# A change to a kernel

A Trainium2 kernel in raw Bass. Each change is traced through the code before it is run; then its result is given, and at the end why.

## The inputs

From the reference program:

~~~python
kernel_name = 'mk_cond_seq_d2_seqx_r8_9f6b7b'
~~~

The reference program's inputs, by name, type and shape:

~~~text
x: float32 [128, 32, 128]
cond_1024: float32 [128, 128]
L0_cond_Wqkv: float32 [128, 384]
L0_cond_bqkv: float32 [384]
L0_cond_Wproj: float32 [128, 128]
L0_cond_bproj: float32 [128]
L0_cond_W1: float32 [128, 512]
L0_cond_b1: float32 [512]
L0_cond_W2: float32 [512, 128]
L0_cond_b2: float32 [128]
L0_cond_Wt: float32 [128, 768]
L0_cond_bt: float32 [768]
L0_cond_g1: float32 [128]
L0_cond_be1: float32 [128]
L0_cond_g2: float32 [128]
L0_cond_be2: float32 [128]
L1_cond_norm1_w: float32 [128]
L1_cond_film1_w: float32 [128, 256]
L1_cond_film1_b: float32 [256]
L1_cond_q_w: float32 [128, 128]
L1_cond_q_b: float32 [128]
L1_cond_k_w: float32 [128, 128]
L1_cond_k_b: float32 [128]
L1_cond_v_w: float32 [128, 128]
L1_cond_v_b: float32 [128]
L1_cond_proj_w: float32 [128, 128]
L1_cond_proj_b: float32 [128]
L1_cond_norm2_w: float32 [128]
L1_cond_film2_w: float32 [128, 256]
L1_cond_film2_b: float32 [256]
L1_cond_mlp_w1: float32 [128, 512]
L1_cond_mlp_b1: float32 [512]
L1_cond_mlp_w2: float32 [512, 128]
L1_cond_mlp_b2: float32 [128]
~~~

## The kernel

This version passes the check below. Parts that the changes do not touch are left out, as marked.

~~~python
from contextlib import ExitStack
import concourse.bass as bass
from concourse import mybir
F32 = mybir.dt.float32
ALU = mybir.AluOpType
ACT = mybir.ActivationFunctionType
AX_X = mybir.AxisListType.X
P = 128
D = 128
NB = 128
L = 32
H, HD = 16, 8
FF = 512
NC = FF // P
TB = P // L
NT = NB * L // P
TG = 4
NG = NT // TG
GB = TG * TB
GN = TG * P
HQ = 4
VW = HD + 1
OW = H * VW
SCALE0 = HD ** -0.5
SCALE1 = D ** -0.5
W_NAMES = [("Wt", 6 * D), ("film1", 2 * D), ("film2", 2 * D), ("Wproj", D), ("v1", D), ("proj1", D),
           ("Wqkv", 3 * D), ("W1_0", FF), ("W2_0", FF), ("q1", D), ("k1", D), ("W1_1", FF), ("W2_1", FF)]
W_AT, W_ALL = {}, 0
for _name, _n in W_NAMES:
    W_AT[_name] = (W_ALL, _n)
    W_ALL += _n
C_NAMES = [("bt", 6), ("g1", 1), ("be1", 1), ("g2", 1), ("be2", 1), ("bq", 1), ("bk", 1), ("bv", 1), ("b1_0", NC),
           ("n1", 1), ("n2", 1), ("f1b", 2), ("f2b", 2), ("q1b", 1), ("k1b", 1), ("v1b", 1), ("b1_1", NC)]
C_AT, C_ALL = {}, 0
for _name, _n in C_NAMES:
    C_AT[_name] = (C_ALL, _n)
    C_ALL += _n
R_NAMES = ["gate0", "gate1", "bproj0", "b2_0", "bproj1", "b2_1"]
def build(nc, x, cond, weights, columns, rows, out):
    with ExitStack() as ctx:
        def sb(name, shape):
            return ctx.enter_context(nc.sbuf_tensor(name, shape, F32))
        def sem(name):
            return ctx.enter_context(nc.semaphore(name))
        gates_d = nc.dram_tensor("gates_scratch", [TB, 2, NT, D], F32, kind="Internal").ap()
        values_d = nc.dram_tensor("values_scratch", [2, P, TG * OW], F32, kind="Internal").ap()
        X = sb("X", [P, NT, D])
        gate = sb("gate", [P, 2, NT, D])
        W = sb("W", [P, W_ALL])
# ... lines 50 to 53 left out
        A, B = sb("A", [D, 4 * NB]), sb("B", [D, 4 * NB])
# ... lines 55 to 61 left out
        v_sb, mk, rstd, shift = (sb(n, [P, 2, TG]) for n in ("v_sb", "mk", "rstd", "shift"))
# ... lines 63 to 65 left out
        Qs, Ks = sb("Qs", [P, 2, GN]), sb("Ks", [P, 2, GN])
        Vs = sb("Vs", [P, 2, TG * OW])
# ... lines 68 to 70 left out
        Sc = sb("Sc", [P, GN])
        Ss, St = sb("Ss", [P, 2, 2, GN]), sb("St", [P, GN])
        PT = sb("PT", [P, 2, GN])
        Ss1, St1 = sb("Ss1", [P, 2, P]), sb("St1", [P, 2, 2 * P])
        rden, On, OTs = sb("rden", [P, 2, 2 * H]), sb("On", [P, 2, GN]), sb("OTs", [P, 2, GN])
        xg, yG = sb("xg", [P, 2, GN]), sb("yG", [P, GN])
        max1, den1, rden1 = sb("max1", [P, TG]), sb("den1", [P, TG]), sb("rden1", [P, TG])
        ssq, squares = sb("ssq", [P, 2, TG]), sb("squares", [P, TG, D])
        gT = Kx
        bank = [ctx.enter_context(nc.psum_tensor(f"bank{i}", [P, 512], F32)) for i in range(8)]
        hT_ps, y_ps = bank[0], bank[1]
        x_in = [sem(f"x_in{i}") for i in range(5)]
        cond_in, col_in, row_in, wt_in, wrest_in, wmlp_in, wup_in = (sem(n) for n in ("cond_in", "col_in", "row_in", "wt_in", "wrest_in", "wmlp_in", "wup_in"))
        consts_ready, zeros_ready = sem("consts_ready"), sem("zeros_ready")
        exp_c, dve_pre = sem("exp_c"), sem("dve_pre")
        condT_ready, ct_ready = sem("condT_ready"), sem("ct_ready")
        film_ready, gate_ready, ab_ready = sem("film_ready"), sem("gate_ready"), sem("ab_ready")
        gates_stored = sem("gates_stored")
        gates_in = [sem(f"gates_in{i}") for i in range(2)]
        fold_ready, fold_copied, rows_ready = sem("fold_ready"), sem("fold_copied"), sem("rows_ready")
        stats_done, mv_done, v_ready, rstd_ready = sem("stats_done"), sem("mv_done"), sem("v_ready"), sem("rstd_ready")
        pool_chain, dve_chain = sem("pool_chain"), sem("dve_chain")
        xhat_ready, hT_ready, hA_ready, h_ready = (
            sem(n) for n in ("xhat_ready", "hT_ready", "hA_ready", "h_ready"))
        xg_ready, y_ready, y_used, x_updated = (
            sem(n) for n in ("xg_ready", "y_ready", "y_used", "x_updated"))
# ... lines 97 to 104 left out
        st_ready = [sem(f"st_ready{i}") for i in range(2)]
        pt_ready = [sem(f"pt_ready{i}") for i in range(2)]
        rden_ready, o_used, ot_ready, ot_moved = (sem(n) for n in ("rden_ready", "o_used", "ot_ready", "ot_moved"))
        qkv1_ready, qk1_moved, v1_moved, s1_ready, max1_ready, s1_used, p1_ready, den1_ready, rden1_ready, p1_scaled, pt1_ready, ssq_ready = (
            sem(n) for n in ("qkv1_ready", "qk1_moved", "v1_moved", "s1_ready", "max1_ready", "s1_used", "p1_ready", "den1_ready",
                             "rden1_ready", "p1_scaled", "pt1_ready", "ssq_ready"))
        u_ready, g_ready = sem("u_ready"), sem("g_ready")
        out_done = sem("out_done")
        def w(name, i=0, n=D):
            at = W_AT[name][0] + i * n
            return W[:, at:at + n]
        def c(name, i=0):
            at = C_AT[name][0] + i
            return col[:, at:at + 1]
        def r(name):
            return row[:, R_NAMES.index(name), :]
        def by_tile(ap):
            return ap.rearrange("p (t d) -> p t d", t=TG)
        def biases(phase):
            return r(["bproj0", "b2_0", "bproj1", "b2_1"][phase]).unsqueeze(1).broadcast_to([P, TG, D])
        def by_seq(ap):
            return ap.rearrange("p (b t) -> p b t", t=L)
        def over_keys(ap):
            return ap.unsqueeze(2).broadcast_to([P, TG, L])
        def wait(eng, s, n):
            if not isinstance(n, int) or n > 0:
                eng.wait_ge(s, n)
        def group_steps(eng, step, first=1, turns=3):
            for g in range(first):
                step(g, g % 2)
            with eng.Fori(0, turns) as i:
                step(i * 2 + first, first % 2)
                step(i * 2 + first + 1, (first + 1) % 2)
            for g in range(first + 2 * turns, NG):
                step(g, g % 2)
        def known(g, low, high):
            return not isinstance(g, int) or low <= g < high
        def x_group(gg):
            if isinstance(gg, int):
                g = gg % NG
                return slice(g * TG, (g + 1) * TG)
            return bass.ds(((gg) % NG) * TG, TG)
        def x_tile(gg, t):
            if isinstance(gg, int):
                return slice((gg % NG) * TG + t, (gg % NG) * TG + t + 1)
            return bass.ds((gg % NG) * TG + t, 1)
        def seqs(gg):
            if isinstance(gg, int):
                return slice(gg * GB, (gg + 1) * GB)
            return bass.ds(gg * GB, GB)
        def of_half(half):
            return range(half * GB // 2, (half + 1) * GB // 2)
        def in_turns(half):
            return [b + TB * t for b in range(half * GB // 2, half * GB // 2 + TB) for t in range(2)]
        def odd(b):
            return b // TB % 2
        def rows_at(b, a):
            return L * ((a + 2 * odd(b)) % HQ)
        def at_v(b, n):
            return (b % TB * TG + b // TB) * HQ * VW + n * VW
        def ot_bank(g):
            return {NG - 2: bank[1], NG - 1: bank[7]}.get(g, bank[3]) if isinstance(g, int) else bank[3]
        def one(gg):
            return slice(gg, gg + 1) if isinstance(gg, int) else bass.ds(gg, 1)
        block = ctx.enter_context(nc.Block())
        @block.sync
        def _(sp):
# ... lines 172 to 180 left out
            def spread_k(g, p):
                sp.wait_ge(k_moved, g + 1)
                sp.wait_ge(s_ready, 2 * g - 2)
                for r in range(HQ):
                    sp.dma_start(Kx[r:P:HQ, p, r, :], Ks[r:P:HQ, p, :]).then_inc(k_spread[p], 16)
            def spread_v(g, p):
# ... lines 187 to 189 left out
                sp.wait_ge(v_stored[p], 16 * (g // 2 + 1))
                wait(sp, pv_done, 2 * g - 2)
                src = values_d[p].rearrange("(q m) (r f) -> r m q f", q=TB, r=HQ)
                for r in range(HQ):
                    sp.dma_start(Vx[L * r:L * (r + 1), p, r, :].rearrange("m (q f) -> m q f", q=TB),
                                 src[r]).then_inc(v_spread[p], 16)
            def spread_gates(i, n, pieces):
                size = NT // pieces
                tiles = slice(n * size, (n + 1) * size)
                wait(sp, gates_in[i], 16 * TB * n)
                for b in range(TB):
                    sp.dma_start(gate[L * b:L * (b + 1), i, tiles, :].rearrange("p t d -> p (t d)"),
                                 gates_d[b:b + 1, i, tiles, :].rearrange("o t d -> o (t d)")
                                 .broadcast_to([L, size * D])).then_inc(gates_in[i], 16)
            sp.wait_ge(gate_ready, 1)
            for b in range(TB):
                sp.dma_start(gates_d[b].rearrange("i t d -> t i d"),
                             gate_b[b:NB:TB, :].rearrange("t (i d) -> t i d", i=2)).then_inc(gates_stored, 16)
            sp.wait_ge(zeros_ready, 1)
            spread_v(0, 0)
            sp.wait_ge(gates_stored, 16 * TB)
            spread_gates(0, 0, NG)
            for g in range(1, NG):
# ... lines 213 to 233 left out
        def _(pool):
# ... lines 235 to 239 left out
            def power(gg, p, skipped=0):
                pool.wait_ge(v_ready, gg + 1)
                wait(pool, xhat_ready, gg - 1)
                pool.tensor_tensor(rstd[:, p, :], v_sb[:, p, :], minus_half[:, :], ALU.pow).then_inc(pool_chain, 1)
                pool.wait_ge(pool_chain, gg + 2 - skipped)
                pool.tensor_tensor(shift[:, p, :], mk[:, p, :], rstd[:, p, :], ALU.mult).then_inc(rstd_ready, 1)
            def add_shift(gg, p, phase=0, g=-1):
                pool.wait_ge(hA_ready, gg + 1)
                if phase == 0:
                    wait(pool, v0_ready, g + 1)
                elif phase == 2:
                    pool.wait_ge(qkv1_ready, 3 * (g + 1))
                else:
                    pool.wait_ge(u_ready, NC * ((phase // 2) * NG + g + 1))
                pool.tensor_tensor(by_seq(h[:, p, :]), by_seq(hA[:, p, :]),
                                   B[:, seqs(gg)].unsqueeze(2).broadcast_to([P, GB, L]), ALU.add).then_inc(h_ready, 1)
            def subtract_max(g, half):
                hh = 2 * g + half
                pool.wait_ge(smax_ready[1], hh + 1)
                wait(pool, st_ready[1], hh - 1)
                pool.tensor_tensor(by_seq(Ss[:, half, 1, :]), by_seq(Sc[:, :]),
                                   smax[:, 1, :].unsqueeze(2).broadcast_to([P, TB * HQ, L]),
                                   ALU.subtract).then_inc(s_shifted[1], 1)
            def keep(phase, g, p):
                gg = phase * NG + g
                wait(pool, x_updated, gg)
                pool.tensor_tensor(by_tile(xg[:, p, :]), X[:, x_group(g), :], biases(phase), ALU.add).then_inc(xg_ready, 1)
            def add_gated(phase, g):
                gg = phase * NG + g
                pool.wait_ge(y_used, gg + 2)
                at = x_group(g) if isinstance(g, int) else bass.ds((gg + NG) % NG * TG, TG)
                pool.tensor_tensor(by_tile(yG[:, :]), by_tile(yG[:, :]), gate[:, phase, at, :], ALU.mult).then_inc(xg_ready, 1)
                pool.wait_ge(xg_ready, gg + 1)
                pool.tensor_tensor(X[:, at, :], X[:, at, :], by_tile(yG[:, :]), ALU.add).then_inc(x_updated, 1)
# ... lines 274 to 282 left out
            def attention0(g, p):
# ... lines 284 to 290 left out
                if known(g, 0, NG - 1):
                    subtract_max(g + 1, 0)
                if not first:
                    pool.wait_ge(gates_in[0], 16 * TB * g)
                    add_gated(0, g - 1)
            def scale_rows(gg, p):
                pool.wait_ge(rstd_ready, gg + 1)
                if isinstance(gg, int) and gg == 2 * NG + 3:
                    pool.wait_ge(hT_ready, gg)
                else:
                    pool.wait_ge(hT_ready, gg - 1)
                at = x_group(gg % NG) if isinstance(gg, int) else bass.ds(gg % NG * TG, TG)
                pool.tensor_tensor(by_tile(xhat[:, p, :]), X[:, at, :],
                                   rstd[:, p, :].unsqueeze(2).broadcast_to([P, TG, D]), ALU.mult).then_inc(xhat_ready, 1)
            def power1(gg, p):
                pool.wait_ge(v_ready, gg + 1)
                wait(pool, xhat_ready, gg - 1)
                pool.tensor_tensor(rstd[:, p, :], v_sb[:, p, :], minus_half[:, :], ALU.pow).then_inc(rstd_ready, 1)
            def attention1(g, p):
                power1(2 * NG + g + 3, 1 - p)
                scale_rows(2 * NG + g + 3, 1 - p)
                add_shift(2 * NG + g + 2, p, 2, g)
                if isinstance(g, int) and g == 0:
                    add_gated(1, 7)
                keep(2, g, p)
            def mlp(phase):
                def step(g, p):
                    gg = phase * NG + g
                    first = isinstance(g, int) and g == 0
                    if phase == 1 and first:
                        power(gg + 3, 1 - p)
                        add_shift(gg + 2, p, phase, g)
                        pool.wait_ge(gates_in[0], 16 * TB * NG)
                        add_gated(0, 7)
                        return
                    if phase == 1 or known(g, 0, 6):
                        add_shift(gg + 2, p, phase, g)
                    if phase == 1:
                        power(gg + 3, 1 - p)
                    elif known(g, 0, 5):
                        power(gg + 3, 1 - p, NG)
                    if phase == 1:
                        if p == 1:
                            pool.wait_ge(gates_in[1], 8 * TB * (g + 1))
                        add_gated(1, g - 1)
                    else:
                        keep(phase, g, p)
                return step
# ... lines 339 to 343 left out
        def _(dve):
            links = [0]
            def link(ins):
                links[0] += 1
                ins.then_inc(dve_pre, 1)
                dve.wait_ge(dve_pre, links[0])
# ... lines 350 to 353 left out
            dve.memset(kind[:, 2, 0:2 * NG], 1e-5)
            dve.memset(kind[:, 2, 2 * NG:], 1e-6)
            dve.memset(mv[:, :, :], 1e-5)
            link(dve.memset(Vs[:, :, :], 1.0))
            dve.wait_ge(consts_ready, 1)
            link(dve.tensor_reduce(r_mask[:, :], ident[:, :].rearrange("p (n r) -> p r n", r=HQ), AX_X, ALU.add))
            def row_stats(gg, tiles=range(TG)):
                for t in tiles:
                    last = dve.bn_stats(stats[:, t, :], X[:, x_tile(gg, t), :])
                if tiles[-1] == TG - 1:
                    last.then_inc(stats_done, 1)
# ... lines 365 to 380 left out
            def modulate(gg, p, stats_of=None):
                if stats_of is not None:
                    dve.wait_ge(stats_done, stats_of + 1)
                dve.wait_ge(hT_ready, gg + 1)
                wait(dve, h_ready, gg - 1)
                dve.tensor_tensor(by_seq(hA[:, p, :]), by_seq(hT_ps[:, :]),
                                  A[:, seqs(gg)].unsqueeze(2).broadcast_to([P, GB, L]), ALU.mult).then_inc(hA_ready, 1)
            def update(phase, g, p):
                gg = phase * NG + g
                dve.wait_ge(y_ready, gg + 1)
                if phase < 2:
                    dve.wait_ge(x_updated, gg + 1)
                    dve.tensor_tensor(by_tile(yG[:, :]), by_tile(y_ps[:, :]), biases(phase), ALU.add).then_inc(y_used, 1)
                else:
                    dve.wait_ge(xg_ready, gg + 1)
                    dve.tensor_tensor(X[:, x_group(g), :], by_tile(y_ps[:, :]), by_tile(xg[:, p, :]),
                                      ALU.add).then_inc(x_updated, 1)
            def row_max(g, half, odd):
                hh = 2 * g + half
                if odd:
                    dve.wait_ge(s_copied, hh + 1)
                else:
                    dve.wait_ge(s_ready, hh + 1)
                dve.tensor_reduce(smax[:, odd, :], by_seq(Sc[:, :] if odd else bank[4][:, :]), AX_X,
                                  ALU.max).then_inc(smax_ready[odd], 1)
            def subtract_max(g, half):
                hh = 2 * g + half
                dve.wait_ge(smax_ready[0], hh + 1)
                wait(dve, st_ready[0], hh - 1)
                dve.tensor_tensor(by_seq(Ss[:, half, 0, :]), by_seq(bank[4][:, :]),
                                  smax[:, 0, :].unsqueeze(2).broadcast_to([P, TB * HQ, L]),
                                  ALU.subtract).then_inc(s_shifted[0], 1)
            def turn(g, half):
                hh = 2 * g + half
                dve.wait_ge(s_shifted[0], hh + 1)
                wait(dve, pt_ready[0], hh)
                dve.transpose(St[:, :], Ss[:, half, 0, :]).then_inc(st_ready[0], 1)
            def shift_scores(g, half):
                row_max(g, half, 0)
                subtract_max(g, half)
                row_max(g, half, 1)
                turn(g, half)
            def place_k(g):
                dve.wait_ge(k_moved, g + 1)
                for r in (0, 1):
                    last = dve.tensor_scalar(Kx[:, g, r, :], Ks[:, g, :], r_mask[:, r:r + 1], None, ALU.mult)
                last.then_inc(k_placed, 1)
# ... lines 428 to 436 left out
            def softmax1(g, p):
                dve.wait_ge(s1_ready, g + 1)
                dve.tensor_reduce(max1[:, :], by_seq(bank[7][:, 0:P]), AX_X, ALU.max).then_inc(max1_ready, 1)
                dve.wait_ge(max1_ready, g + 1)
                dve.tensor_tensor(by_seq(Ss1[:, p, :]), by_seq(bank[7][:, 0:P]), over_keys(max1[:, :]),
                                  ALU.subtract).then_inc(s1_used, 1)
            def normalise1(g, p):
                dve.wait_ge(p1_ready, g + 1)
                dve.tensor_reduce(den1[:, :], by_seq(St1[:, p, 0:P]), AX_X, ALU.add).then_inc(den1_ready, 1)
                dve.wait_ge(den1_ready, g + 1)
                dve.reciprocal(rden1[:, :], den1[:, :]).then_inc(rden1_ready, 1)
                dve.wait_ge(rden1_ready, g + 1)
                dve.tensor_tensor(by_seq(St1[:, p, P:2 * P]), by_seq(St1[:, p, 0:P]), over_keys(rden1[:, :]),
                                  ALU.mult).then_inc(p1_scaled, 1)
                dve.wait_ge(p1_scaled, g + 1)
                if known(g, 2, NG):
                    dve.wait_ge(y_ready, 2 * NG + g - 1)
                dve.transpose(PT[:, p, 0:P], St1[:, p, P:2 * P]).then_inc(pt1_ready, 1)
            def move_v1(g, p):
                dve.wait_ge(qkv1_ready, 3 * g + 3)
                if known(g, 2, NG):
                    dve.wait_ge(y_ready, 2 * NG + g - 1)
                dve.tensor_copy(Vs[:, p, 0:GN], bank[4][:, :]).then_inc(v1_moved, 1)
            def mean_square(gg, p):
                dve.wait_ge(ssq_ready, gg - 2 * NG - 2)
                wait(dve, rstd_ready, gg - 1)
                dve.tensor_scalar(v_sb[:, p, :], ssq[:, p, :], 1.0 / D, 1e-6, ALU.mult, ALU.add).then_inc(v_ready, 1)
            def first_stats(gg):
                dve.wait_ge(x_in[gg], 16)
                row_stats(gg)
                dve.wait_ge(stats_done, gg + 1)
                aggregate(gg, gg % 2, True)
# ... lines 469 to 541 left out
            def mlp(phase):
                def step(g, p):
                    gg = phase * NG + g
                    skipped = 0 if phase == 1 else NG
                    if isinstance(g, int) and g == 0:
                        if phase == 1:
                            normalise(7, 1, 1)
                        else:
                            softmax1(7, 1)
                            update(2, 6, 0)
                            normalise1(7, 1)
                    first = isinstance(g, int) and g == 0
                    if first and phase == 1:
                        modulate(gg + 2, p)
                        update(0, 7, 1)
                        return
                    if phase < 3 or known(g, 0, 5):
                        row_stats(gg + 3)
                    if first:
                        dve.wait_ge(stats_done, gg + 4 - skipped)
                        aggregate(gg + 3, 1 - p, False, skipped)
                        modulate(gg + 2, p)
                    elif phase < 3 or known(g, 0, 5):
                        modulate(gg + 2, p, gg + 3 - skipped)
                        aggregate(gg + 3, 1 - p, False, skipped)
                    elif g < 6:
                        modulate(gg + 2, p)
                    if first and phase == 3:
                        update(2, 7, 1)
                    elif not first:
                        update(phase, g - 1, 1 - p)
                return step
            def attention1(g, p):
                first = isinstance(g, int) and g == 0
                if not first:
                    softmax1(g - 1, 1 - p)
                if known(g, 2, NG):
                    update(2, g - 2, p)
                if not first:
                    normalise1(g - 1, 1 - p)
                move_v1(g, p)
                mean_square(2 * NG + g + 3, 1 - p)
                if first:
                    update(1, 7, 1)
                modulate(2 * NG + g + 2, p)
            group_steps(dve, attention0)
            group_steps(dve, mlp(1))
            group_steps(dve, attention1, first=2)
            group_steps(dve, mlp(3), turns=2)
            dve.wait_ge(xg_ready, 4 * NG)
            for half in range(2):
                dve.wait_ge(y_ready, 4 * NG + half)
                lo, hi = 2 * half, 2 * half + 2
                dve.tensor_tensor(X[:, NT - TG + lo:NT - TG + hi, :], by_tile(bank[6 + half][:, :])[:, lo:hi, :],
                                  by_tile(xg[:, 1, :])[:, lo:hi, :], ALU.add).then_inc(x_updated, 1)
        @block.scalar
        def _(act):
# ... lines 599 to 618 left out
            def move_q(g, p):
                act.wait_ge(q_ready, g + 1)
                act.activation(Qs[:, p, :], bank[2][:, :], ACT.Identity, bias=q_bias[:, :], scale=SCALE0).then_inc(q_moved, 1)
            def place_k(g):
                act.wait_ge(k_moved, g + 1)
                for r in (2, 3):
                    last = act.activation(Kx[:, g, r, :], Ks[:, g, :], ACT.Copy, scale=r_mask[:, r:r + 1])
                last.then_inc(k_placed, 1)
            def move_k(g, p):
                act.wait_ge(k_ready, g + 1)
                act.activation(Ks[:, p, :], bank[3][:, :], ACT.Identity, bias=c("bk")).then_inc(k_moved, 1)
            def move_v(g, p):
                act.wait_ge(v0_ready, g + 1)
                vs = Vs[:, p, :].rearrange("p (n w) -> p n w", w=VW)
                act.activation(vs[:, :, 0:HD], bank[2][:, :].rearrange("p (n d) -> p n d", d=HD),
                               ACT.Copy).then_inc(v_moved, 1)
            def copy_scores(g, half):
                act.wait_ge(s_ready, 2 * g + half + 1)
                wait(act, s_shifted[1], 2 * g + half)
                act.activation(Sc[:, :], bank[5][:, :], ACT.Copy).then_inc(s_copied, 1)
            def exps(g, half):
                hh = 2 * g + half
                for n, turned in enumerate((St, bank[7])):
                    act.wait_ge(st_ready[n], hh + 1)
                    if n == 0:
                        wait(act, pv_done, hh)
                    act.activation(PT[:, n, :], turned[:, :], ACT.Exp).then_inc(pt_ready[n], 1)
            def move_o(g, p):
                act.wait_ge(ot_ready, g + 1)
                act.activation(OTs[:, p, :], ot_bank(g)[:, :], ACT.Copy).then_inc(ot_moved, 1)
            def gelus(m, p, chunks=range(NC)):
                for n in chunks:
                    if not (isinstance(m, int) and m == 0 and n < 2):
                        act.wait_ge(u_ready, NC * m + n + 1)
                    bias = c("b1_0" if m_layer[0] == 0 else "b1_1", n)
                    act.activation(gT[:, p, n, :], bank[2 + n][:, :], ACT.Gelu, bias=bias).then_inc(g_ready, 1)
# ... lines 655 to 691 left out
            def mlp(phase):
                def step(g, p):
                    m_layer[0] = phase // 2
                    m = (phase // 2) * NG + g
                    first = isinstance(g, int) and g == 0
                    if first and phase == 3:
                        exps1(7, 1)
                    if first and phase == 1:
                        act.wait_ge(q_ready, NG + 1)
                        act.wait_ge(k_ready, NG + 1)
                    gelus(m, p)
                    if first and phase == 1:
                        move_o(7, 1)
                    if phase < 3 or not isinstance(g, int) or g < 5:
                        apply(phase * NG + g + 3, 1 - p)
                return step
            def exps1(g, p):
                act.wait_ge(s1_used, g + 1)
                if known(g, 2, NG):
                    act.wait_ge(pt1_ready, g - 1)
                act.activation(St1[:, p, 0:P], Ss1[:, p, :], ACT.Exp, scale=SCALE1).then_inc(p1_ready, 1)
            def sum_squares(gg, p, tiles):
                if tiles[0] == 0:
                    act.wait_ge(x_updated, gg - NG + 2)
                    act.wait_ge(v_ready, gg - 1)
                for t in tiles:
                    last = act.activation(squares[:, t, :], X[:, x_tile(gg, t), :], ACT.Square, accum_out=ssq[:, p, t:t + 1])
                if tiles[-1] == TG - 1:
                    last.then_inc(ssq_ready, 1)
            def move_qk1(g, p, which):
                act.wait_ge(qkv1_ready, 3 * g + which + 1)
                if which == 0:
                    act.activation(Qs[:, p, :], bank[2][:, :], ACT.Identity, bias=c("q1b")).then_inc(qk1_moved, 1)
                else:
                    act.activation(Ks[:, p, :], bank[3][:, :], ACT.Identity, bias=c("k1b")).then_inc(qk1_moved, 1)
            def attention1(g, p):
                first = isinstance(g, int) and g == 0
                if not first:
                    exps1(g - 1, 1 - p)
                sum_squares(2 * NG + g + 3, 1 - p, (0, 1))
                move_qk1(g, p, 0)
                move_qk1(g, p, 1)
                sum_squares(2 * NG + g + 3, 1 - p, (2, 3))
            group_steps(act, mlp(1))
            group_steps(act, attention1, first=2)
            group_steps(act, mlp(3), turns=2)
        @block.tensor
        def _(pe):
# ... lines 740 to 742 left out
            def rows_T(gg, p):
                pe.wait_ge(xhat_ready, gg + 1)
                wait(pe, hA_ready, gg)
                for t in range(TG):
                    last = pe.transpose(hT_ps[:, P * t:P * (t + 1)], xhat[:, p, P * t:P * (t + 1)], ident[:, :])
                last.then_inc(hT_ready, 1)
# ... lines 749 to 761 left out
            def up(phase, g, p, chunks=range(NC)):
                m = (phase // 2) * NG + g
                pe.wait_ge(h_ready, phase * NG + g + 1)
                for n in chunks:
                    wait(pe, g_ready, NC * (m - 1) + n + 1)
                    last = pe.matmul(bank[2 + n][:, :], w(f"W1_{phase // 2}", n), h[:, p, :], start=True, stop=True)
                    last.then_inc(u_ready, 3 if isinstance(m, int) and m == 0 and n == 2 else 1)
            def queries0(g, p):
                pe.wait_ge(h_ready, g + 1)
                wait(pe, v_moved, g)
                pe.matmul(bank[2][:, :], w("Wqkv", 0), h[:, p, :], start=True, stop=True).then_inc(q_ready, 1)
            def keys0(g, p):
                pe.wait_ge(h_ready, g + 1)
                if isinstance(g, int) and g < 3:
                    wait(pe, k_moved, g)
                else:
                    wait(pe, ot_moved, g - 2)
                pe.matmul(bank[3][:, :], w("Wqkv", 1), h[:, p, :], start=True, stop=True).then_inc(k_ready, 1)
# ... lines 780 to 916 left out
            def down(phase, g, p, y=(y_ps, y_ps)):
                gg, m = phase * NG + g, (phase // 2) * NG + g
                pe.wait_ge(g_ready, NC * (m + 1))
                if phase == 1:
                    pe.wait_ge(y_used, gg + 1)
                elif y[0] is y_ps:
                    pe.wait_ge(x_updated, gg + 1)
                for t in range(TG):
                    if y[0] is not y_ps and t == TG // 2:
                        last.then_inc(y_ready, 1)
                    for n in range(NC):
                        last = pe.matmul(y[t // 2][:, P * t:P * (t + 1)], gT[:, p, n, P * t:P * (t + 1)],
                                         w(f"W2_{phase // 2}", n), start=(n == 0), stop=(n == NC - 1))
                last.then_inc(y_ready, 1)
            def qkv1(g, p):
                pe.wait_ge(h_ready, 2 * NG + g + 1)
                wait(pe, qk1_moved, 2 * g)
                pe.matmul(bank[2][:, :], w("q1"), h[:, p, :], start=True, stop=True).then_inc(qkv1_ready, 1)
                pe.matmul(bank[3][:, :], w("k1"), h[:, p, :], start=True, stop=True).then_inc(qkv1_ready, 1)
                wait(pe, v1_moved, g)
                for t in range(TG):
                    last = pe.matmul(bank[4][:, P * t:P * (t + 1)], h[:, p, P * t:P * (t + 1)], wvp[:, :],
                                     start=True, stop=True)
                last.then_inc(qkv1_ready, 1)
            def scores1(g, p):
                pe.wait_ge(qk1_moved, 2 * g + 2)
                wait(pe, s1_used, g)
                for t in range(TG):
                    for b in range(TB):
                        at = slice(P * t + L * b, P * t + L * (b + 1))
                        last = pe.matmul(bank[7][L * b:L * (b + 1), L * t:L * (t + 1)], Qs[:, p, at], Ks[:, p, at],
                                         start=True, stop=True)
                last.then_inc(s1_ready, 1)
            def wait_values1(g):
                pe.wait_ge(pt1_ready, g + 1)
                pe.wait_ge(v1_moved, g + 1)
                if isinstance(g, int) and g == 0:
                    pe.wait_ge(y_used, 2 * NG + 1)
                else:
                    pe.wait_ge(x_updated, 2 * NG + g + 1)
# ... lines 957 to 960 left out
                        last = pe.matmul(y_ps[rows_of, P * t:P * (t + 1)], PT[rows_of, p, L * t:L * (t + 1)],
                                         Vs[rows_of, p, P * t:P * (t + 1)], start=True, stop=True)
                last.then_inc(y_ready, 1)
            def mlp(phase):
                def step(g, p):
                    gg = phase * NG + g
                    first = isinstance(g, int) and g == 0
                    if first and phase == 1:
                        rows_T(NG + 2, 0)
                        up(1, 1, 1, (0,))
                        output_T(7, 1)
                        up(1, 1, 1, (1,))
                        project0(7, 1)
                        up(1, 1, 1, (2, 3))
                        return
                    elif first:
                        pe.wait_ge(v1_moved, NG)
                        up(phase, g, p)
                    elif not (phase == 1 and isinstance(g, int) and g == 1):
                        up(phase, g, p)
                    if phase < 3 or not isinstance(g, int) or g < 6:
                        rows_T(gg + 2, p)
                    if not first:
                        down(phase, g - 1, 1 - p)
                    elif phase == 3:
                        wait_values1(7)
                        values1(1)
                return step
            def attention1(g, p):
                first = isinstance(g, int) and g == 0
                if first:
                    pe.wait_ge(g_ready, NC * NG)
                qkv1(g, p)
                if first:
                    down(1, 7, 1)
                rows_T(2 * NG + g + 2, p)
                if known(g, 1, NG):
                    wait_values1(g - 1)
                scores1(g, p)
                if known(g, 1, NG):
                    values1(1 - p)
# ... lines 1002 to 1005 left out
def kernel(x, cond_1024, L0_cond_Wqkv, L0_cond_bqkv, L0_cond_Wproj, L0_cond_bproj, L0_cond_W1, L0_cond_b1,
# ... lines 1007 to 1013 left out
    def heads(m, *order):
        return m.reshape(m.shape[:-1] + (HQ, HQ, HD)).transpose(*range(m.ndim - 1), *(m.ndim - 1 + n for n in order)).reshape(m.shape)
    def chunks(m):
        return m.reshape(-1, P, m.shape[-1]).swapaxes(0, 1).reshape(P, -1)
    wqkv = np.asarray(L0_cond_Wqkv).reshape(D, 3, D)
    bqkv = np.asarray(L0_cond_bqkv).reshape(3, D)
    bt = np.asarray(L0_cond_bt).reshape(6, D)
    ws = {"Wt": L0_cond_Wt, "film1": L1_cond_film1_w, "film2": L1_cond_film2_w, "Wproj": L0_cond_Wproj,
          "v1": L1_cond_v_w, "proj1": L1_cond_proj_w, "Wqkv": np.concatenate([heads(wqkv[:, 0], 0, 2, 1), heads(wqkv[:, 1], 0, 2, 1), heads(wqkv[:, 2], 1, 0, 2)], axis=1), "W1_0": L0_cond_W1,
          "W2_0": chunks(np.asarray(L0_cond_W2)), "q1": L1_cond_q_w, "k1": L1_cond_k_w, "W1_1": L1_cond_mlp_w1,
          "W2_1": chunks(np.asarray(L1_cond_mlp_w2))}
    cs = {"bt": bt, "g1": L0_cond_g1, "be1": L0_cond_be1, "g2": L0_cond_g2, "be2": L0_cond_be2, "bq": heads(bqkv[0], 0, 2, 1),
          "bk": heads(bqkv[1], 0, 2, 1), "bv": bqkv[2], "b1_0": L0_cond_b1, "n1": L1_cond_norm1_w, "n2": L1_cond_norm2_w,
          "f1b": L1_cond_film1_b, "f2b": L1_cond_film2_b, "q1b": L1_cond_q_b, "k1b": L1_cond_k_b, "v1b": L1_cond_v_b,
          "b1_1": L1_cond_mlp_b1}
    rs = {"gate0": bt[2], "gate1": bt[5], "bproj0": L0_cond_bproj, "b2_0": L0_cond_b2, "bproj1": L1_cond_proj_b,
          "b2_1": L1_cond_mlp_b2}
# ... lines 1031 to 1038 left out
    aps = [nc.dram_tensor(n, a.shape, mybir.dt.from_np(a.dtype), kind="ExternalInput").ap() for n, a in arrays.items()]
    out = nc.dram_tensor("out", (NB * L, D), F32, kind="ExternalOutput").ap()
# ... lines 1041 to 1044 left out
~~~

## The check

Each version is built for the chip and then run in the instruction-level simulator with its race detector on. The run must end, and the outputs must be finite and agree with the reference within bounds. A version can fail by a data race, a semaphore race, a deadlock, NaN or inf, wrong values, a read of memory that it has not written, or a refusal by the build. The simulator fills memory that was never written with NaN and refuses most reads of bytes that still belong to an earlier tile.

## Change 1, to the kernel above

~~~diff
--- before.py
+++ after.py
@@ -24,13 +24,13 @@
 SCALE0 = HD ** -0.5
 SCALE1 = D ** -0.5
 W_NAMES = [("Wt", 6 * D), ("film1", 2 * D), ("film2", 2 * D), ("Wproj", D), ("v1", D), ("proj1", D),
-           ("Wqkv", 3 * D), ("W1_0", FF), ("W2_0", FF), ("q1", D), ("k1", D), ("W1_1", FF), ("W2_1", FF)]
+           ("Wqkv", 3 * D), ("W1_0", FF), ("W2_0", FF), ("q1T", D), ("k1T", D + 1), ("W1_1", FF), ("W2_1", FF)]
 W_AT, W_ALL = {}, 0
 for _name, _n in W_NAMES:
     W_AT[_name] = (W_ALL, _n)
     W_ALL += _n
 C_NAMES = [("bt", 6), ("g1", 1), ("be1", 1), ("g2", 1), ("be2", 1), ("bq", 1), ("bk", 1), ("bv", 1), ("b1_0", NC),
-           ("n1", 1), ("n2", 1), ("f1b", 2), ("f2b", 2), ("q1b", 1), ("k1b", 1), ("v1b", 1), ("b1_1", NC)]
+           ("n1", 1), ("n2", 1), ("f1b", 2), ("f2b", 2), ("q1b", 1), ("v1b", 1), ("b1_1", NC)]
 C_AT, C_ALL = {}, 0
 for _name, _n in C_NAMES:
     C_AT[_name] = (C_ALL, _n)
@@ -71,14 +71,18 @@
         Sc = sb("Sc", [P, GN])
         Ss, St = sb("Ss", [P, 2, 2, GN]), sb("St", [P, GN])
         PT = sb("PT", [P, 2, GN])
-        Ss1, St1 = sb("Ss1", [P, 2, P]), sb("St1", [P, 2, 2 * P])
+        Ss1, Pn1 = sb("Ss1", [P, 2, P]), sb("Pn1", [P, 2, P])
         rden, On, OTs = sb("rden", [P, 2, 2 * H]), sb("On", [P, 2, GN]), sb("OTs", [P, 2, GN])
         xg, yG = sb("xg", [P, 2, GN]), sb("yG", [P, GN])
         max1, den1, rden1 = sb("max1", [P, TG]), sb("den1", [P, TG]), sb("rden1", [P, TG])
         ssq, squares = sb("ssq", [P, 2, TG]), sb("squares", [P, TG, D])
+        eps1 = sb("eps1", [P, 1])
+        wqk = sb("wqk", [D, D + 2])
         gT = Kx
         bank = [ctx.enter_context(nc.psum_tensor(f"bank{i}", [P, 512], F32)) for i in range(8)]
         hT_ps, y_ps = bank[0], bank[1]
+        def exp1_ps(p):
+            return bank[5 + p][:, 0:P]
         x_in = [sem(f"x_in{i}") for i in range(5)]
         cond_in, col_in, row_in, wt_in, wrest_in, wmlp_in, wup_in = (sem(n) for n in ("cond_in", "col_in", "row_in", "wt_in", "wrest_in", "wmlp_in", "wup_in"))
         consts_ready, zeros_ready = sem("consts_ready"), sem("zeros_ready")
@@ -88,6 +92,7 @@
         gates_stored = sem("gates_stored")
         gates_in = [sem(f"gates_in{i}") for i in range(2)]
         fold_ready, fold_copied, rows_ready = sem("fold_ready"), sem("fold_copied"), sem("rows_ready")
+        wqk_ready, wqk_copied = sem("wqk_ready"), sem("wqk_copied")
         stats_done, mv_done, v_ready, rstd_ready = sem("stats_done"), sem("mv_done"), sem("v_ready"), sem("rstd_ready")
         pool_chain, dve_chain = sem("pool_chain"), sem("dve_chain")
         xhat_ready, hT_ready, hA_ready, h_ready = (
@@ -105,8 +110,8 @@
         st_ready = [sem(f"st_ready{i}") for i in range(2)]
         pt_ready = [sem(f"pt_ready{i}") for i in range(2)]
         rden_ready, o_used, ot_ready, ot_moved = (sem(n) for n in ("rden_ready", "o_used", "ot_ready", "ot_moved"))
-        qkv1_ready, qk1_moved, v1_moved, s1_ready, max1_ready, s1_used, p1_ready, den1_ready, rden1_ready, p1_scaled, pt1_ready, ssq_ready = (
-            sem(n) for n in ("qkv1_ready", "qk1_moved", "v1_moved", "s1_ready", "max1_ready", "s1_used", "p1_ready", "den1_ready",
+        qv1_ready, q1_moved, v1_moved, s1_ready, max1_ready, s1_used, p1_ready, den1_ready, rden1_ready, p1_scaled, pt1_ready, ssq_ready = (
+            sem(n) for n in ("qv1_ready", "q1_moved", "v1_moved", "s1_ready", "max1_ready", "s1_used", "p1_ready", "den1_ready",
                              "rden1_ready", "p1_scaled", "pt1_ready", "ssq_ready"))
         u_ready, g_ready = sem("u_ready"), sem("g_ready")
         out_done = sem("out_done")
@@ -196,11 +201,10 @@
             def spread_gates(i, n, pieces):
                 size = NT // pieces
                 tiles = slice(n * size, (n + 1) * size)
-                wait(sp, gates_in[i], 16 * TB * n)
-                for b in range(TB):
-                    sp.dma_start(gate[L * b:L * (b + 1), i, tiles, :].rearrange("p t d -> p (t d)"),
-                                 gates_d[b:b + 1, i, tiles, :].rearrange("o t d -> o (t d)")
-                                 .broadcast_to([L, size * D])).then_inc(gates_in[i], 16)
+                wait(sp, gates_in[i], 16 * n)
+                sp.dma_start(gate[:, i, tiles, :].rearrange("(b m) t d -> b m (t d)", b=TB),
+                             gates_d[:, i, tiles, :].rearrange("b t d -> b (t d)").unsqueeze(1)
+                             .broadcast_to([TB, L, size * D])).then_inc(gates_in[i], 16)
             sp.wait_ge(gate_ready, 1)
             for b in range(TB):
                 sp.dma_start(gates_d[b].rearrange("i t d -> t i d"),
@@ -248,7 +252,7 @@
                 if phase == 0:
                     wait(pool, v0_ready, g + 1)
                 elif phase == 2:
-                    pool.wait_ge(qkv1_ready, 3 * (g + 1))
+                    pool.wait_ge(s1_ready, g + 1)
                 else:
                     pool.wait_ge(u_ready, NC * ((phase // 2) * NG + g + 1))
                 pool.tensor_tensor(by_seq(h[:, p, :]), by_seq(hA[:, p, :]),
@@ -291,7 +295,7 @@
                 if known(g, 0, NG - 1):
                     subtract_max(g + 1, 0)
                 if not first:
-                    pool.wait_ge(gates_in[0], 16 * TB * g)
+                    pool.wait_ge(gates_in[0], 16 * g)
                     add_gated(0, g - 1)
             def scale_rows(gg, p):
                 pool.wait_ge(rstd_ready, gg + 1)
@@ -312,7 +316,6 @@
                 add_shift(2 * NG + g + 2, p, 2, g)
                 if isinstance(g, int) and g == 0:
                     add_gated(1, 7)
-                keep(2, g, p)
             def mlp(phase):
                 def step(g, p):
                     gg = phase * NG + g
@@ -320,7 +323,7 @@
                     if phase == 1 and first:
                         power(gg + 3, 1 - p)
                         add_shift(gg + 2, p, phase, g)
-                        pool.wait_ge(gates_in[0], 16 * TB * NG)
+                        pool.wait_ge(gates_in[0], 16 * NG)
                         add_gated(0, 7)
                         return
                     if phase == 1 or known(g, 0, 6):
@@ -331,7 +334,7 @@
                         power(gg + 3, 1 - p, NG)
                     if phase == 1:
                         if p == 1:
-                            pool.wait_ge(gates_in[1], 8 * TB * (g + 1))
+                            pool.wait_ge(gates_in[1], 8 * (g + 1))
                         add_gated(1, g - 1)
                     else:
                         keep(phase, g, p)
@@ -354,6 +357,7 @@
             dve.memset(kind[:, 2, 0:2 * NG], 1e-5)
             dve.memset(kind[:, 2, 2 * NG:], 1e-6)
             dve.memset(mv[:, :, :], 1e-5)
+            dve.memset(eps1[:, :], 1e-6)
             link(dve.memset(Vs[:, :, :], 1.0))
             dve.wait_ge(consts_ready, 1)
             link(dve.tensor_reduce(r_mask[:, :], ident[:, :].rearrange("p (n r) -> p r n", r=HQ), AX_X, ALU.add))
@@ -391,8 +395,12 @@
                 if phase < 2:
                     dve.wait_ge(x_updated, gg + 1)
                     dve.tensor_tensor(by_tile(yG[:, :]), by_tile(y_ps[:, :]), biases(phase), ALU.add).then_inc(y_used, 1)
-                else:
-                    dve.wait_ge(xg_ready, gg + 1)
+                elif phase == 2:
+                    dve.wait_ge(x_updated, gg + 1)
+                    dve.tensor_tensor(X[:, x_group(g), :], by_tile(y_ps[:, :]), X[:, x_group(g), :],
+                                      ALU.add).then_inc(x_updated, 1)
+                else:
+                    dve.wait_ge(xg_ready, gg + 1 - NG)
                     dve.tensor_tensor(X[:, x_group(g), :], by_tile(y_ps[:, :]), by_tile(xg[:, p, :]),
                                       ALU.add).then_inc(x_updated, 1)
             def row_max(g, half, odd):
@@ -442,25 +450,21 @@
                                   ALU.subtract).then_inc(s1_used, 1)
             def normalise1(g, p):
                 dve.wait_ge(p1_ready, g + 1)
-                dve.tensor_reduce(den1[:, :], by_seq(St1[:, p, 0:P]), AX_X, ALU.add).then_inc(den1_ready, 1)
+                dve.tensor_reduce(den1[:, :], by_seq(exp1_ps(p)), AX_X, ALU.add).then_inc(den1_ready, 1)
                 dve.wait_ge(den1_ready, g + 1)
                 dve.reciprocal(rden1[:, :], den1[:, :]).then_inc(rden1_ready, 1)
                 dve.wait_ge(rden1_ready, g + 1)
-                dve.tensor_tensor(by_seq(St1[:, p, P:2 * P]), by_seq(St1[:, p, 0:P]), over_keys(rden1[:, :]),
+                dve.tensor_tensor(by_seq(Pn1[:, p, :]), by_seq(exp1_ps(p)), over_keys(rden1[:, :]),
                                   ALU.mult).then_inc(p1_scaled, 1)
                 dve.wait_ge(p1_scaled, g + 1)
                 if known(g, 2, NG):
                     dve.wait_ge(y_ready, 2 * NG + g - 1)
-                dve.transpose(PT[:, p, 0:P], St1[:, p, P:2 * P]).then_inc(pt1_ready, 1)
+                dve.transpose(PT[:, p, 0:P], Pn1[:, p, :]).then_inc(pt1_ready, 1)
             def move_v1(g, p):
-                dve.wait_ge(qkv1_ready, 3 * g + 3)
+                dve.wait_ge(qv1_ready, 2 * g + 2)
                 if known(g, 2, NG):
                     dve.wait_ge(y_ready, 2 * NG + g - 1)
-                dve.tensor_copy(Vs[:, p, 0:GN], bank[4][:, :]).then_inc(v1_moved, 1)
-            def mean_square(gg, p):
-                dve.wait_ge(ssq_ready, gg - 2 * NG - 2)
-                wait(dve, rstd_ready, gg - 1)
-                dve.tensor_scalar(v_sb[:, p, :], ssq[:, p, :], 1.0 / D, 1e-6, ALU.mult, ALU.add).then_inc(v_ready, 1)
+                dve.tensor_tensor(by_tile(Vs[:, p, 0:GN]), by_tile(bank[4][:, :]), biases(2), ALU.add).then_inc(v1_moved, 1)
             def first_stats(gg):
                 dve.wait_ge(x_in[gg], 16)
                 row_stats(gg)
@@ -554,6 +558,8 @@
                     if first and phase == 1:
                         modulate(gg + 2, p)
                         update(0, 7, 1)
+                        dve.wait_ge(wqk_ready, 1)
+                        dve.tensor_copy(wqk[:, :], bank[6][:, 0:D + 2]).then_inc(wqk_copied, 1)
                         return
                     if phase < 3 or known(g, 0, 5):
                         row_stats(gg + 3)
@@ -580,7 +586,6 @@
                 if not first:
                     normalise1(g - 1, 1 - p)
                 move_v1(g, p)
-                mean_square(2 * NG + g + 3, 1 - p)
                 if first:
                     update(1, 7, 1)
                 modulate(2 * NG + g + 2, p)
@@ -588,7 +593,7 @@
             group_steps(dve, mlp(1))
             group_steps(dve, attention1, first=2)
             group_steps(dve, mlp(3), turns=2)
-            dve.wait_ge(xg_ready, 4 * NG)
+            dve.wait_ge(xg_ready, 3 * NG)
             for half in range(2):
                 dve.wait_ge(y_ready, 4 * NG + half)
                 lo, hi = 2 * half, 2 * half + 2
@@ -709,30 +714,30 @@
                 act.wait_ge(s1_used, g + 1)
                 if known(g, 2, NG):
                     act.wait_ge(pt1_ready, g - 1)
-                act.activation(St1[:, p, 0:P], Ss1[:, p, :], ACT.Exp, scale=SCALE1).then_inc(p1_ready, 1)
+                act.activation(exp1_ps(p), Ss1[:, p, :], ACT.Exp, scale=SCALE1).then_inc(p1_ready, 1)
             def sum_squares(gg, p, tiles):
                 if tiles[0] == 0:
                     act.wait_ge(x_updated, gg - NG + 2)
-                    act.wait_ge(v_ready, gg - 1)
                 for t in tiles:
-                    last = act.activation(squares[:, t, :], X[:, x_tile(gg, t), :], ACT.Square, accum_out=ssq[:, p, t:t + 1])
+                    last = act.activation(squares[:, t, :], X[:, x_tile(gg, t), :], ACT.Square, scale=D ** -0.5,
+                                          accum_out=ssq[:, p, t:t + 1])
                 if tiles[-1] == TG - 1:
                     last.then_inc(ssq_ready, 1)
-            def move_qk1(g, p, which):
-                act.wait_ge(qkv1_ready, 3 * g + which + 1)
-                if which == 0:
-                    act.activation(Qs[:, p, :], bank[2][:, :], ACT.Identity, bias=c("q1b")).then_inc(qk1_moved, 1)
-                else:
-                    act.activation(Ks[:, p, :], bank[3][:, :], ACT.Identity, bias=c("k1b")).then_inc(qk1_moved, 1)
+                    act.wait_ge(ssq_ready, gg - 2 * NG - 2)
+                    act.wait_ge(rstd_ready, gg - 1)
+                    act.activation(v_sb[:, p, :], ssq[:, p, :], ACT.Identity, bias=eps1[:, :]).then_inc(v_ready, 1)
+            def move_q1(g, p):
+                act.wait_ge(qv1_ready, 2 * g + 1)
+                act.activation(Qs[:, p, :], bank[2][:, :], ACT.Identity, bias=wqk[:, D + 1:D + 2]).then_inc(q1_moved, 1)
             def attention1(g, p):
                 first = isinstance(g, int) and g == 0
                 if not first:
                     exps1(g - 1, 1 - p)
                 sum_squares(2 * NG + g + 3, 1 - p, (0, 1))
-                move_qk1(g, p, 0)
-                move_qk1(g, p, 1)
+                move_q1(g, p)
                 sum_squares(2 * NG + g + 3, 1 - p, (2, 3))
             group_steps(act, mlp(1))
+            act.wait_ge(wqk_copied, 1)
             group_steps(act, attention1, first=2)
             group_steps(act, mlp(3), turns=2)
         @block.tensor
@@ -928,24 +933,27 @@
                         last = pe.matmul(y[t // 2][:, P * t:P * (t + 1)], gT[:, p, n, P * t:P * (t + 1)],
                                          w(f"W2_{phase // 2}", n), start=(n == 0), stop=(n == NC - 1))
                 last.then_inc(y_ready, 1)
-            def qkv1(g, p):
+            def qv1(g, p):
                 pe.wait_ge(h_ready, 2 * NG + g + 1)
-                wait(pe, qk1_moved, 2 * g)
-                pe.matmul(bank[2][:, :], w("q1"), h[:, p, :], start=True, stop=True).then_inc(qkv1_ready, 1)
-                pe.matmul(bank[3][:, :], w("k1"), h[:, p, :], start=True, stop=True).then_inc(qkv1_ready, 1)
+                wait(pe, q1_moved, g)
+                pe.matmul(bank[2][:, :], wqk[:, 0:D], h[:, p, :], start=True, stop=True).then_inc(qv1_ready, 1)
                 wait(pe, v1_moved, g)
                 for t in range(TG):
                     last = pe.matmul(bank[4][:, P * t:P * (t + 1)], h[:, p, P * t:P * (t + 1)], wvp[:, :],
                                      start=True, stop=True)
-                last.then_inc(qkv1_ready, 1)
+                last.then_inc(qv1_ready, 1)
             def scores1(g, p):
-                pe.wait_ge(qk1_moved, 2 * g + 2)
+                pe.wait_ge(q1_moved, g + 1)
                 wait(pe, s1_used, g)
                 for t in range(TG):
-                    for b in range(TB):
-                        at = slice(P * t + L * b, P * t + L * (b + 1))
-                        last = pe.matmul(bank[7][L * b:L * (b + 1), L * t:L * (t + 1)], Qs[:, p, at], Ks[:, p, at],
-                                         start=True, stop=True)
+                    for n in range(2):
+                        for b in range(TB):
+                            at = slice(P * t + L * b, P * t + L * (b + 1))
+                            to = bank[7][L * b:L * (b + 1), L * t:L * (t + 1)]
+                            if n == 0:
+                                pe.matmul(to, h[:, p, at], wqk[:, D:D + 1].broadcast_to([D, L]), start=True, stop=False)
+                            else:
+                                last = pe.matmul(to, Qs[:, p, at], h[:, p, at], start=False, stop=True)
                 last.then_inc(s1_ready, 1)
             def wait_values1(g):
                 pe.wait_ge(pt1_ready, g + 1)
@@ -961,6 +969,10 @@
                         last = pe.matmul(y_ps[rows_of, P * t:P * (t + 1)], PT[rows_of, p, L * t:L * (t + 1)],
                                          Vs[rows_of, p, P * t:P * (t + 1)], start=True, stop=True)
                 last.then_inc(y_ready, 1)
+            def fold_qk():
+                pe.wait_ge(o_used, 2 * NG)
+                pe.matmul(bank[6][:, 0:D + 1], w("q1T"), w("k1T", 0, D + 1), start=True, stop=True)
+                pe.matmul(bank[6][:, D + 1:D + 2], w("k1T"), c("q1b"), start=True, stop=True).then_inc(wqk_ready, 1)
             def mlp(phase):
                 def step(g, p):
                     gg = phase * NG + g
@@ -978,6 +990,8 @@
                         up(phase, g, p)
                     elif not (phase == 1 and isinstance(g, int) and g == 1):
                         up(phase, g, p)
+                    else:
+                        fold_qk()
                     if phase < 3 or not isinstance(g, int) or g < 6:
                         rows_T(gg + 2, p)
                     if not first:
@@ -990,7 +1004,8 @@
                 first = isinstance(g, int) and g == 0
                 if first:
                     pe.wait_ge(g_ready, NC * NG)
-                qkv1(g, p)
+                    pe.wait_ge(wqk_copied, 1)
+                qv1(g, p)
                 if first:
                     down(1, 7, 1)
                 rows_T(2 * NG + g + 2, p)
@@ -1020,11 +1035,11 @@
     bt = np.asarray(L0_cond_bt).reshape(6, D)
     ws = {"Wt": L0_cond_Wt, "film1": L1_cond_film1_w, "film2": L1_cond_film2_w, "Wproj": L0_cond_Wproj,
           "v1": L1_cond_v_w, "proj1": L1_cond_proj_w, "Wqkv": np.concatenate([heads(wqkv[:, 0], 0, 2, 1), heads(wqkv[:, 1], 0, 2, 1), heads(wqkv[:, 2], 1, 0, 2)], axis=1), "W1_0": L0_cond_W1,
-          "W2_0": chunks(np.asarray(L0_cond_W2)), "q1": L1_cond_q_w, "k1": L1_cond_k_w, "W1_1": L1_cond_mlp_w1,
+          "W2_0": chunks(np.asarray(L0_cond_W2)), "q1T": np.asarray(L1_cond_q_w).T, "k1T": np.concatenate([np.asarray(L1_cond_k_w).T, np.asarray(L1_cond_k_b)[:, None]], axis=1), "W1_1": L1_cond_mlp_w1,
           "W2_1": chunks(np.asarray(L1_cond_mlp_w2))}
     cs = {"bt": bt, "g1": L0_cond_g1, "be1": L0_cond_be1, "g2": L0_cond_g2, "be2": L0_cond_be2, "bq": heads(bqkv[0], 0, 2, 1),
           "bk": heads(bqkv[1], 0, 2, 1), "bv": bqkv[2], "b1_0": L0_cond_b1, "n1": L1_cond_norm1_w, "n2": L1_cond_norm2_w,
-          "f1b": L1_cond_film1_b, "f2b": L1_cond_film2_b, "q1b": L1_cond_q_b, "k1b": L1_cond_k_b, "v1b": L1_cond_v_b,
+          "f1b": L1_cond_film1_b, "f2b": L1_cond_film2_b, "q1b": L1_cond_q_b, "v1b": L1_cond_v_b,
           "b1_1": L1_cond_mlp_b1}
     rs = {"gate0": bt[2], "gate1": bt[5], "bproj0": L0_cond_bproj, "b2_0": L0_cond_b2, "bproj1": L1_cond_proj_b,
           "b2_1": L1_cond_mlp_b2}
~~~

### Trace

1. Hunks in order.
- Weight and column tables: `q1T`, `k1T` (D+1 wide), `k1b` dropped.
- Buffers: `St1` becomes `Pn1`; new `eps1`, `wqk`, `exp1_ps(p)` = bank 5+p; semaphores `wqk_ready`, `wqk_copied`, `qv1_ready`, `q1_moved`.
- Gates: one DMA per piece, counts 16 per piece.
- Pool: `add_shift` phase 2 waits `s1_ready`; `keep(2)` gone.
- DVE: `update(2)` adds into X; `xg_ready` counts drop NG; `normalise1` reads PSUM; `move_v1` adds `biases(2)`; `mean_square` gone; `wqk` copy.
- ACT: exp into PSUM, scaled squares, writes `v_sb`, `move_q1`.
- PE: `qv1`, two-matmul `scores1`, `fold_qk`.
- Host: transposed weights.

2. Is the folded algebra right? `fold_qk` gives bank 6 columns 0..127 = q1T.T @ k1T = Wq Wk^T = M, column 128 = Wq bk, column 129 = `w("k1T")`.T @ bq = Wk bq. `Qs` = M^T h_q + Wk bq, and `scores1` forms Qs·h_k + h_q·(Wq bk). Only the constant bq·bk is missing, which softmax cancels. `w("k1T")` defaults to n=D, so it skips the bias column. The values agree.

3. PSUM accumulation in bank 7. For each t, four `start=True, stop=False` matmuls go to quadrants b=0..3, then four `start=False`. The Trainium skill's PSUM page says a start clears the bank's bits only in the quadrants written. Those four open groups are in different quadrants, and the next t starts after they close. No partial sum is lost. In `fold_qk` the second start clears bits, not data, and nothing accumulates later.

4. Can bank 6 be overwritten early? `fold_qk` waits `o_used` at 2*NG. The O lines are left out (weigh0, normalise), so the count of two per group is not printed; the `2 * H` wide `rden` and `pv_done` counted as 2g fit per-half use. `fold_qk` runs in the `else` of PE step 1. That branch already has to be an integer g==1, as `up(1, 1, ...)` was issued in step 0. DVE waits `wqk_ready` at the end of its step 0, after `update(0, 7, 1)`. PE needs step-0 DVE results before the fold, all issued before that wait, and from ACT the gelus of m=0 and `move_o(7, 1)`. No cycle.

5. Are q1T and k1T loaded at the fold? `mlp` and `down` print no weight wait, so `W2_0` must be waited for earlier; the waits for the rest are in left-out lines. Four left-out lines end PE, about enough for the final loops and last down, so those waits apparently precede mlp(1). `wqk` readers: ACT waits `wqk_copied` before attention1, PE waits it at g=0. `eps1` is written before the linked `Vs` memset, far before ACT reads it.

6. exp banks. g=0 writes bank 5 after waiting `s1_used`, which follows PE's wait for `g_ready` at NC * NG and so ACT's read of chunk 3 of gelu m=7; g=1 writes bank 6 after `wqk_copied`. For g=2 onward `pt1_ready >= g-1` means group g-2 was normalised. At the end, `up(3, 0)` writes bank 5 after `v1_moved >= 8`; DVE's `move_v1(7)` follows `normalise1(6)`, the last reader of bank 5. Bank 6 is read by `normalise1(7)`; PE passes `pt1_ready >= 8` before the final down. ACT fp32 writes and DVE reads of PSUM are legal, and attention1's PE writes use banks 0, 1, 2, 4 and 7.

7. Could `v_ready` be raised by two engines out of order? Index 18 is DVE's, from mlp(1) step 7; index 19 is ACT's. ACT ran `apply(18)` just before; apply is left out, but it produces xhat 18, which needs rstd 18 and so `v_ready` 19. At the other end ACT raises index 26 in attention1(7), then `exps1(7)` on the same strict FIFO; DVE's `normalise1(7)` waits `p1_ready >= 8` before `aggregate(27)`. Both changes of owner are ordered.

8. `v_sb` and `ssq`. `v_sb[p]` for gg waits `rstd_ready >= gg-1`, meaning index gg-2 was consumed; for gg=19 that is 18. `ssq_ready >= gg-18` is 1 at gg=19, 8 at gg=26, so the accumulator output is waited for before its read. The removed `v_ready` wait guarded DVE's read of `ssq`; that reader is now ACT, and its wait on `s1_used` in `exps1` comes, through Pool, PE and DVE, after that read. Scale D^-0.5 inside Square gives 1/D. Correct.

9. Does `add_shift` on `s1_ready` deadlock? Pool step g issues `scale_rows(19+g)` first, then waits `s1_ready >= g+1`. PE step g needs xhat 18+g (Pool step g-1, before its wait), h index 16+g (Pool step g-2), and `x_updated >= 16+g`. At g=1 the last is `y_used >= 17` from DVE step 0. For g=0, `add_gated(1, 7)` now follows scores1(0), which needs nothing from it. ACT step 4 needs `x_updated` 17, long supplied. h[p] is rewritten only after qv1 and scores1 read it.

10. Residual counts. `update` number gg waits `x_updated >= gg+1`, so the count has one early increment; `update(2,0)` waits 17, which is `add_gated(1,7)`. `sum_squares(24)` waits 18, which is `update(2,0)`. Without `keep(2)`, phase 3's keep g gives xg_ready 17+g; `gg + 1 - NG` = 17+g and the final 3*NG = 24 match. xg[p] reuse is covered by `x_updated >= 24+g`. `move_v1` adding bproj to V is exact because normalised weights sum to one; it has one PSUM input.

11. Gates DMA. Piece counts: attention waits 16g for piece g-1; phase 1 at odd g waits 8(g+1), so g=7 gives 64 = four pieces. Each piece waits for the one before. The destination is `"(b m) t d -> b m (t d)"`: steps of 32 rows, then 1 row. The Trainium skill's DMA page warns that an SBUF-side pattern whose non-leading dim steps whole partitions mis-addresses. Here b and m cover partitions 0..127 in order and merge exactly into one dim 0 of 128; the source keeps [4],[0 step,32],[512] on DRAM for the first gate. Whether the builder merges the dims is not printed. In flat indexing every byte lands right. This remains an open risk, not a shown failure.

12. Space: per partition St1 to Pn1 frees 1024 bytes, `wqk`, `eps1` and the k1T column add 528, so the total falls.

13. Weighing: every order change and count closes on printed lines. The riskiest new accesses are the split-partition gates destination, which closes only if the two dims merge, and the reuse of bank 5 by `up(3, 0)`, closed by `pe.wait_ge(v1_moved, NG)`. The forecast is a pass with the gates DMA as the main doubt.

Verdict before the run: it passes the check (chance of passing: 73 in 100).

### Result

The version was refused by the build.

~~~text
AssertionError: Cannot rearrange SBTensorHandle or PSumTensorHandle across different partitions
  line 1056, in kernel: build(nc, *aps, out)
  line 175, in build: @block.sync
  line 215, in _: spread_gates(0, 0, NG)
  line 205, in spread_gates: sp.dma_start(gate[:, i, tiles, :].rearrange("(b m) t d -> b m (t d)", b=TB),
~~~

## Trying a fix

Step 11 of the trace already found this as its open risk: the message refuses the view of `gate` by `"(b m) t d -> b m (t d)"` in `spread_gates(0, 0, NG)`, where b and m split the partitions. A repair needs contiguous partition blocks, so four DMAs per piece, and 16 * TB counted wherever `gates_in` is waited on.

~~~diff
--- before.py
+++ after.py
@@ -202,8 +202,9 @@
                 size = NT // pieces
                 tiles = slice(n * size, (n + 1) * size)
-                wait(sp, gates_in[i], 16 * n)
-                sp.dma_start(gate[:, i, tiles, :].rearrange("(b m) t d -> b m (t d)", b=TB),
-                             gates_d[:, i, tiles, :].rearrange("b t d -> b (t d)").unsqueeze(1)
-                             .broadcast_to([TB, L, size * D])).then_inc(gates_in[i], 16)
+                wait(sp, gates_in[i], 16 * TB * n)
+                for b in range(TB):
+                    sp.dma_start(gate[L * b:L * (b + 1), i, tiles, :].rearrange("p t d -> p (t d)"),
+                                 gates_d[b:b + 1, i, tiles, :].rearrange("o t d -> o (t d)")
+                                 .broadcast_to([L, size * D])).then_inc(gates_in[i], 16)
             sp.wait_ge(gate_ready, 1)
             for b in range(TB):
@@ -296,5 +297,5 @@
                     subtract_max(g + 1, 0)
                 if not first:
-                    pool.wait_ge(gates_in[0], 16 * g)
+                    pool.wait_ge(gates_in[0], 16 * TB * g)
                     add_gated(0, g - 1)
             def scale_rows(gg, p):
@@ -324,5 +325,5 @@
                         power(gg + 3, 1 - p)
                         add_shift(gg + 2, p, phase, g)
-                        pool.wait_ge(gates_in[0], 16 * NG)
+                        pool.wait_ge(gates_in[0], 16 * TB * NG)
                         add_gated(0, 7)
                         return
@@ -335,5 +336,5 @@
                     if phase == 1:
                         if p == 1:
-                            pool.wait_ge(gates_in[1], 8 * (g + 1))
+                            pool.wait_ge(gates_in[1], 8 * TB * (g + 1))
                         add_gated(1, g - 1)
                     else:
~~~

Each destination now covers one block of 32 partitions, so no view splits the partition dimension. Each piece raises `gates_in` by 64; the wait between pieces and all three Pool waits count in 64s, and the second gate's odd steps ask for 64 per pair of groups. The build stopped before the other engines were traced, so a second fault could be hidden in the fold, the two-matmul scores or the exp in PSUM. Their counts close on the printed lines, so a pass is likely. Chance of passing: 82 in 100.

The patched version passed the check.

The run confirms that the refusal is gone and that the rest of change 1 passes; the patched version was not run on a chip. The patch cures the fault but gives up the single gates DMA per piece. "A repair needs contiguous partition blocks, so four DMAs per piece" is too strong: the message refuses only the split view. "Their counts close on the printed lines" is too strong as well: the `o_used` count, the weight waits and what `apply` does rest on left-out lines.

## Why change 1 failed

The message gives the deciding rule: a `rearrange` of an SBTensorHandle or PSumTensorHandle may not split its partition axis, and the refusal comes when the view is made, here although the rows would stay in order. Before the change `gate[L * b:L * (b + 1), i, tiles, :]` only sliced that axis, and `"p t d -> p (t d)"` merged free axes alone.

On a chip. The build refuses this version, so no program exists and nothing reaches a chip.

The trace in hindsight. Step 11 reached the right line and left it an open risk, but went wrong in the argument against it. It answered the skill page's warning by saying that the two dims "merge exactly into one dim 0 of 128", which assumes a later merge, while the printed view already has m, a partition step, in second place. The kernel's own lines pointed the other way: the removed gate spread sliced one block of rows at a time, and `spread_v` still writes `Vx[L * r:L * (r + 1), p, r, :]` in that manner. Step 13 kept this as the main doubt, yet the forecast was a pass.

Step 13 also says that every order change and count closes on printed lines. That is too strong: step 4 infers the `o_used` count, step 5 the weight waits and step 7 what `apply` does, all from left-out lines. The failure did not come from these, and the patched version passed with them unchanged.

To carry over. When several row-block DMAs are folded into one, check whether the SBUF side's view splits the partition axis: a split such as `(b m) ... -> b m ...` is refused even when the rows are contiguous. Slicing the partition axis, or leaving it whole, and merging only free axes avoids that refusal; the semaphore counts must then follow the number of DMAs.
